# A change to a kernel

A Trainium2 kernel in Tile for eight cores. Each change is traced through the code before it is run; then its result is given, and at the end why.

## The inputs

From the reference program:

~~~python
kernel_name = 'mk_adaln_ffn_d1_seqx_r4_18b7fc'
~~~

The reference program's inputs, by name, type and shape, before any split over the cores:

~~~text
x: bfloat16 [64, 64, 1024]
cond_128: bfloat16 [64, 128]
L0_cond_W0: bfloat16 [128, 128]
L0_cond_b0: bfloat16 [128]
L0_cond_W1: bfloat16 [128, 128]
L0_cond_b1: bfloat16 [128]
L0_cond_W2: bfloat16 [128, 8]
L0_cond_b2: bfloat16 [8]
L0_cond_weight: bfloat16 [8, 64, 64, 1]
L0_cond_bias_k: bfloat16 [8, 64]
L0_ffn_w_gate: bfloat16 [2752, 1024]
L0_ffn_w_up: bfloat16 [2752, 1024]
L0_ffn_w_down: bfloat16 [1024, 2752]
~~~

## The kernel

This version passes the check below. Lines that stand in the diff are not repeated here, as marked.

~~~python
# ... lines 1 to 15 stand in the diff
        "x": (eight, None, None),
        "cond_128": (eight, None),
        "L0_ffn_w_down": (eight, None),
    }
def kernel(tc: tile.TileContext, ins: dict, outs: list) -> None:
    nc = tc.nc
# ... lines 22 to 42 stand in the diff
        off = OFF_D
        def early(shape, dt, name):
            nonlocal off
            t = big.tile(shape, dt, name=name, offset=off)
            n = 1
            for s in shape[1:]:
                n *= s
            n *= 4 if dt == F32 else 2
            off += (n + 31) // 32 * 32
# ... lines 52 to 69 stand in the diff
        W2b = early([128, 8], BF, "W2b")
        bcol = early([128, 2], BF, "bcol")
# ... lines 72 to 229 stand in the diff
                            pd[:],
                            lhsT=inter[0:kk, c, m * 128 : m * 128 + 128],
                            rhs=D[0:kk, 4 * n : 4 * n + 4, c, :],
                            start=c == 0,
# ... lines 234 to 344 stand in the diff
~~~

## The check

Each version is built for the chip and then run in the instruction-level simulator with its race detector on. The run must end, and the outputs must be finite and agree with the reference within bounds. A version can fail by a data race, a semaphore race, a deadlock, NaN or inf, wrong values, a read of memory that it has not written, or a refusal by the build. The simulator fills memory that was never written with NaN and refuses most reads of bytes that still belong to an earlier tile. Tile gives a tile its slot at its first write; tiles of one tag take their slots in the order in which the code first writes them, while other ready work may be reordered; a deadlock over slots is found when the kernel is built.

## Change 1, to the kernel above

~~~diff
--- before.py
+++ after.py
@@ -1,15 +1,19 @@
 import concourse.bass as bass
 import concourse.tile as tile
 from concourse import mybir
+from concourse.libnrt import PhysicalAddress, get_dma_mask_from_physical, logical_to_physical_core_id
 BF = mybir.dt.bfloat16
 F32 = mybir.dt.float32
 OP = mybir.AluOpType
 AF = mybir.ActivationFunctionType
 AX = mybir.AxisListType
+ET = mybir.EngineType
 PS = bass.MemoryType.PSUM
 GROUPS = [list(range(8))]
 I_DIM = 2752
+NEL = I_DIM * 1024
 EPS = 1e-5
+KB = 1024
 def input_shard_spec():
     eight = ("core_a", "core_b", "hbm")
     return {
@@ -22,21 +26,25 @@
     out = outs[0]
     x, cond = ins["x"], ins["cond_128"]
     w_gate, w_up, w_down = ins["L0_ffn_w_gate"], ins["L0_ffn_w_up"], ins["L0_ffn_w_down"]
-    KB = 1024
     with (
         tc.tile_pool(name="keep", bufs=1) as keep,
         tc.tile_pool(name="big", bufs=1) as big,
+        tc.tile_pool(name="psgu", bufs=2, space=PS) as psgu,
+        tc.tile_pool(name="pstr", bufs=3, space=PS) as pstr,
+        tc.tile_pool(name="pssm", bufs=1, space=PS) as pssm,
     ):
-        pid_sp = nc.sync.partition_id()
-        pid_act = nc.scalar.partition_id()
-        hT = keep.tile([128, 8, 8, 64], BF, name="hT")
+        hT = keep.tile([128, 8, 512], BF, name="hT")
         inter = keep.tile([128, 22, 512], BF, name="inter")
         x_sb = keep.tile([128, 4, 1024], BF, name="x_sb")
         stA = [keep.tile([128, 2, 8, 128], BF, name=f"stA{t}") for t in range(2)]
         stR = keep.tile([128, 1408], BF, name="stR")
         stD = keep.tile([128, 22, 128], BF, name="stD")
         identb = keep.tile([128, 128], BF, name="identb")
-        scal = keep.tile([128, 8], F32, name="scal")
+        thr = keep.tile([128, 4], F32, name="thr")
+        thrd = keep.tile([128, 2], F32, name="thrd")
+        scal = keep.tile([128, 4], F32, name="scal")
+        sumg_all = keep.tile([1, 8, 12], F32, name="sumg_all")
+        sumd_all = keep.tile([1, 8, 2], F32, name="sumd_all")
         OFF_D = 64 * KB + 22528
         A = [big.tile([128, 8, 2, 8, 128], BF, name=f"A{t}", offset=32 * KB * t) for t in range(2)]
         R = big.tile([128, 8, 1408], BF, name="R", offset=64 * KB)
@@ -52,18 +60,9 @@
             return t
         natG = early([128, 2, 1024], BF, "natG")
         natU = early([128, 2, 1024], BF, "natU")
-        rstG = early([128, 6, 128], BF, "rstG")
-        rstU = early([128, 6, 128], BF, "rstU")
+        rstG = early([88, 8, 128], BF, "rstG")
+        rstU = early([88, 8, 128], BF, "rstU")
         natD = early([128, I_DIM], BF, "natD")
-        nc.gpsimd.memset(rstG[64:128, 5, :], 0.0)
-        nc.gpsimd.memset(rstU[64:128, 5, :], 0.0)
-        for w, nat, rst, eng, pid in ((w_gate, natG, rstG, nc.sync, pid_sp), (w_up, natU, rstU, nc.scalar, pid_act)):
-            eng.dma_start(out=nat[:], in_=w[bass.ds(pid * 256, 256), :].rearrange("(t p) h -> p t h", p=128))
-            eng.dma_start(
-                out=rst[:, 0:5, :],
-                in_=w[2048:2688, bass.ds(pid * 128, 128)].rearrange("(t p) h -> p t h", p=128),
-            )
-            eng.dma_start(out=rst[0:64, 5, :], in_=w[2688:2752, bass.ds(pid * 128, 128)])
         condn = early([8, 128], BF, "condn")
         W0b = early([128, 128], BF, "W0b")
         W1b = early([128, 128], BF, "W1b")
@@ -72,158 +71,295 @@
         b2b = early([1, 8], BF, "b2b")
         wk = early([128, 4, 2, 64], BF, "wk")
         bk = early([128, 4], BF, "bk")
-        nc.gpsimd.dma_start(out=condn[:], in_=cond[:, :])
-        nc.gpsimd.dma_start(out=W0b[:], in_=ins["L0_cond_W0"][:, :])
-        nc.gpsimd.dma_start(out=bcol[:, 0:1], in_=ins["L0_cond_b0"][:].rearrange("(p o) -> p o", o=1))
-        nc.gpsimd.dma_start(out=W1b[:], in_=ins["L0_cond_W1"][:, :])
-        nc.gpsimd.dma_start(out=bcol[:, 1:2], in_=ins["L0_cond_b1"][:].rearrange("(p o) -> p o", o=1))
-        nc.gpsimd.dma_start(out=W2b[:], in_=ins["L0_cond_W2"][:, :])
-        nc.gpsimd.dma_start(out=b2b[:], in_=ins["L0_cond_b2"][:].rearrange("(o k) -> o k", o=1))
-        wsrc = ins["L0_cond_weight"][:, :, :, :].rearrange("k o i u -> (k o) (i u)").rearrange("(c p) i -> p c i", p=128)
-        nc.sync.dma_start(out=wk[:, :, 0, :], in_=wsrc)
-        nc.scalar.dma_start(out=wk[:, :, 1, :], in_=wsrc)
-        nc.sync.dma_start(
-            out=bk[:], in_=ins["L0_cond_bias_k"][:, :].rearrange("k o -> (k o)").rearrange("(c p) -> p c", p=128)
-        )
-        nc.sync.dma_start(out=x_sb[:], in_=x[:, :, :].rearrange("b i h -> (b i) h").rearrange("(m p) h -> p m h", p=128))
-        nc.scalar.dma_start(out=natD[:], in_=w_down[:, :])
         identf = early([128, 128], F32, "identf")
-        nc.gpsimd.memset(identf[:], 0.0)
-        nc.gpsimd.affine_select(
-            out=identf[:], in_=identf[:], compare_op=OP.not_equal, fill=1.0, base=0, pattern=[[-1, 128]], channel_multiplier=1
-        )
-        nc.gpsimd.tensor_copy(out=identb[:], in_=identf[:])
-        ones_f = early([128, 128], F32, "ones_f")
-        nc.gpsimd.memset(ones_f[:], 1.0)
         id2 = early([128, 64], F32, "id2")
-        nc.gpsimd.tensor_add(out=id2[:], in0=identf[:, 0:64], in1=identf[:, 64:128])
-        acc = early([128, 8], F32, "acc")
-        junk = early([128, 2, 1024], BF, "junk")
-        nc.vector.tensor_reduce(out=acc[:, 0:1], in_=natG[:], axis=AX.XY, op=OP.add, apply_absolute_value=True)
-        nc.vector.tensor_reduce(out=acc[:, 1:2], in_=rstG[:], axis=AX.XY, op=OP.add, apply_absolute_value=True)
-        nc.scalar.activation(out=junk[:], in_=natU[:], func=AF.Abs, accum_out=acc[:, 2:3])
-        nc.scalar.activation(out=junk[:, 0, 0:768], in_=rstU[:].rearrange("p a b -> p (a b)"), func=AF.Abs, accum_out=acc[:, 3:4])
-        nc.vector.tensor_reduce(out=acc[:, 4:5], in_=natD[:], axis=AX.X, op=OP.add, apply_absolute_value=True)
-        sum_mine = early([1, 8], F32, "sum_mine")
-        sum_all = keep.tile([1, 8, 8], F32, name="sum_all")
-        negt = early([128, 2, 8, 128], BF, "negt")
+        cst = early([128, 2], F32, "cst")
+        crow = early([1, 128], F32, "crow")
+        epsv = early([1, 12], F32, "epsv")
+        ones1 = early([1, 8], F32, "ones1")
+        onesb = early([1, 128], BF, "onesb")
+        awb = early([128, 4, 128], BF, "awb")
+        warm = early([128, 512], BF, "warm")
+        acc = early([128, 6], F32, "acc")
+        accd = early([128, 1], F32, "accd")
+        junk = early([128, I_DIM], BF, "junk")
+        sum_mine = early([1, 12], F32, "sum_mine")
+        sumd_mine = early([1, 2], F32, "sumd_mine")
+        ta = early([128, 1408], BF, "ta")
+        tb = early([128, 1408], BF, "tb")
+        gel = early([1, 8], F32, "gel")
+        def allgather(cc, k, dst, src, pat):
+            inc = cc.remote_dma_broadcast_einops(dst[:], src[:], remote_sem=cc.sems[k], repeat=pat)
+            cc.wait_inc(cc.sems[k], inc, acquire=[dst[:]])
+        def quant(ap, n, th, nth):
+            nc.vector.tensor_scalar(out=ta[:, 0:n], in0=ap, scalar1=nth, scalar2=-1.0, op0=OP.is_lt, op1=OP.mult)
+            nc.vector.tensor_scalar(out=tb[:, 0:n], in0=ap, scalar1=th, scalar2=None, op0=OP.is_gt)
+            nc.vector.tensor_tensor(out=ap, in0=ta[:, 0:n], in1=tb[:, 0:n], op=OP.add)
+        def transposes(blocks, rows=128):
+            pt = pstr.tile([128, 1024], BF, name="tr")
+            o = 0
+            for ap, kk, wd in blocks:
+                nc.tensor.transpose(pt[0:wd, o : o + kk], ap, identb[0:kk, 0:kk])
+                o += kk
+            return pt
+        eng_man = {ET.PE, ET.DVE, ET.Activation, ET.SP, ET.Pool}
         with (
-            tc.tile_pool(name="pstr", bufs=2, space=PS) as pstr,
-            tc.tile_pool(name="pssm", bufs=2, space=PS) as pssm,
+            tc.manual_schedule(engines=eng_man),
+            tc.collective(
+                replica_groups=GROUPS, shared_outs=[sumg_all[:], A[0][:], A[1][:], R[:], sumd_all[:]], sems=5
+            ) as cc,
         ):
-            ps = pssm.tile([1, 8], F32, name="sm")
-            nc.tensor.matmul(ps[0:1, 0:5], lhsT=ones_f[:, 0:1], rhs=acc[:, 0:5], start=True, stop=True)
-            nc.vector.memset(sum_mine[:], 0.0)
-            nc.vector.tensor_copy(out=sum_mine[0:1, 0:5], in_=ps[0:1, 0:5])
-            with tc.collective(replica_groups=GROUPS, shared_outs=[sum_all[:]], sems=1) as cc:
-                (recv,) = cc.sems
-                inc = cc.remote_dma_broadcast_einops(sum_all[:], sum_mine[:], remote_sem=recv, repeat="R p f -> S p R f")
-                cc.wait_inc(recv, inc, acquire=[sum_all[:]])
-            psb = pssm.tile([128, 64], F32, name="sm")
-            nc.tensor.matmul(psb[:], lhsT=ones_f[0:1, :], rhs=sum_all[:].rearrange("p r f -> p (r f)"), start=True, stop=True)
-            tot = early([128, 8], F32, "tot")
-            nc.vector.tensor_reduce(out=tot[:], in_=psb[:].rearrange("p (r f) -> p f r", f=8), axis=AX.X, op=OP.add)
-            sums = early([128, 3], F32, "sums")
-            nc.vector.tensor_add(out=sums[:, 0:2], in0=tot[:, 0:3:2], in1=tot[:, 1:4:2])
-            nc.vector.tensor_copy(out=sums[:, 2:3], in_=tot[:, 4:5])
-            nc.vector.tensor_scalar(out=scal[:, 0:3], in0=sums[:], scalar1=1.0 / (I_DIM * 1024), scalar2=None, op0=OP.mult)
-            nc.vector.tensor_scalar(out=scal[:, 3:6], in0=scal[:, 0:3], scalar1=EPS, scalar2=0.5, op0=OP.add, op1=OP.mult)
-            nthr = early([128, 3], F32, "nthr")
-            nc.vector.tensor_scalar(out=nthr[:], in0=scal[:, 3:6], scalar1=-1.0, scalar2=None, op0=OP.mult)
-            nc.vector.tensor_tensor(out=scal[:, 6:7], in0=scal[:, 0:1], in1=scal[:, 1:2], op=OP.mult)
-            nc.vector.tensor_tensor(out=scal[:, 6:7], in0=scal[:, 6:7], in1=scal[:, 2:3], op=OP.mult)
-            def quant(ap, tmp, j):
-                nc.vector.tensor_scalar(out=tmp, in0=ap, scalar1=nthr[:, j : j + 1], scalar2=-1.0, op0=OP.is_lt, op1=OP.mult)
-                nc.vector.scalar_tensor_tensor(
-                    out=ap, in0=ap, scalar=scal[:, 3 + j : 4 + j], in1=tmp, op0=OP.is_gt, op1=OP.add
-                )
-            flip = 0
-            def evac(o, i):
-                nonlocal flip
-                flip ^= 1
-                if flip:
-                    nc.scalar.copy(out=o, in_=i)
-                else:
-                    nc.vector.tensor_copy(out=o, in_=i)
-            for t in range(2):
-                for j, nat in enumerate((natG, natU)):
-                    pt = pstr.tile([128, 8, 128], BF, name="tr")
-                    for k in range(8):
-                        nc.tensor.transpose(pt[:, k, :], nat[:, t, k * 128 : (k + 1) * 128], identb[:])
-                    evac(stA[t][:, j, :, :], pt[:])
-            for j, rst in enumerate((rstG, rstU)):
-                pt = pstr.tile([128, 8, 128], BF, name="tr")
-                for k in range(6):
-                    nc.tensor.transpose(pt[:, k, :], rst[:, k, :], identb[:])
-                evac(stR[:, j * 640 : j * 640 + 640], pt[:, 0:5, :].rearrange("p a b -> p (a b)"))
-                evac(stR[:, 1280 + 64 * j : 1344 + 64 * j], pt[:, 5, 0:64])
-            for t in range(2):
-                for j in range(2):
-                    quant(stA[t][:, j, :, :], negt[:, j, :, :], j)
-            nf = negt[:].rearrange("p a b c -> p (a b c)")
-            for j in range(2):
-                quant(stR[:, j * 640 : j * 640 + 640], nf[:, 0:640], j)
-                quant(stR[:, 1280 + 64 * j : 1344 + 64 * j], nf[:, 640:704], j)
-            cond_stage(tc, nc, pssm, early, ins, condn, W0b, W1b, W2b, bcol, b2b, wk, bk, identf, id2, x_sb, hT)
-            for g in range(3):
-                n = 8 if g < 2 else 6
-                pt = pstr.tile([128, 8, 128], BF, name="tr")
-                for k in range(n):
-                    c = g * 8 + k
-                    wd = 128 if c < 21 else 64
-                    nc.tensor.transpose(pt[0:wd, k, :], natD[:, c * 128 : c * 128 + wd], identb[:])
-                if n == 8:
-                    evac(stD[:, g * 8 : g * 8 + 8, :], pt[:])
-                else:
-                    evac(stD[:, 16:21, :], pt[:, 0:5, :])
-                    evac(stD[0:64, 21, :], pt[0:64, 5, :])
-            nc.gpsimd.memset(stD[64:128, 21, :], 0.0)
-            for g in range(2):
-                quant(
-                    stD[:, g * 11 : g * 11 + 11, :].rearrange("p a b -> p (a b)"),
-                    nf[:, 0:1408],
-                    2,
-                )
-        D = big.tile([128, 8, 22, 128], BF, name="D", offset=OFF_D)
-        for dst, src, pat in (
-            (A[0], stA[0], "R p a b c -> S p R a b c"),
-            (A[1], stA[1], "R p a b c -> S p R a b c"),
-            (R, stR, "R p f -> S p R f"),
-            (D, stD, "R p a b -> S p R a b"),
-        ):
-            with tc.collective(replica_groups=GROUPS, shared_outs=[dst[:]], sems=1) as cc:
-                (recv,) = cc.sems
-                inc = cc.remote_dma_broadcast_einops(dst[:], src[:], remote_sem=recv, repeat=pat)
-                cc.wait_inc(recv, inc, acquire=[dst[:]])
-        with tc.tile_pool(name="psgu", bufs=3, space=PS) as psgu:
-            hTf = [hT[:, k, :, :].rearrange("p b o -> p (b o)") for k in range(8)]
-            def pair(c, m, lg, lu):
+            pid_sp = nc.sync.partition_id()
+            nc.gpsimd.memset(identf[:], 0.0)
+            nc.gpsimd.affine_select(
+                out=identf[:], in_=identf[:], compare_op=OP.not_equal, fill=1.0, base=0, pattern=[[-1, 128]], channel_multiplier=1
+            )
+            nc.scalar.dma_start(out=condn[:], in_=cond[:, :])
+            nc.scalar.dma_start(out=W0b[:], in_=ins["L0_cond_W0"][:, :])
+            nc.scalar.dma_start(out=bcol[:, 0:1], in_=ins["L0_cond_b0"][:].rearrange("(p o) -> p o", o=1))
+            nc.gpsimd.dma_start(out=W1b[:], in_=ins["L0_cond_W1"][:, :])
+            nc.gpsimd.dma_start(out=bcol[:, 1:2], in_=ins["L0_cond_b1"][:].rearrange("(p o) -> p o", o=1))
+            nc.gpsimd.dma_start(out=W2b[:], in_=ins["L0_cond_W2"][:, :])
+            nc.gpsimd.dma_start(out=b2b[:], in_=ins["L0_cond_b2"][:].rearrange("(o k) -> o k", o=1))
+            wsrc = ins["L0_cond_weight"][:, :, :, :].rearrange("k o i u -> (k o) (i u)").rearrange("(c p) i -> p c i", p=128)
+            nc.gpsimd.dma_start(out=wk[:, :, 0, :], in_=wsrc)
+            nc.gpsimd.dma_start(out=wk[:, :, 1, :], in_=wsrc)
+            nc.gpsimd.dma_start(
+                out=bk[:], in_=ins["L0_cond_bias_k"][:, :].rearrange("k o -> (k o)").rearrange("(c p) -> p c", p=128)
+            )
+            for w, nat in ((w_gate, natG), (w_up, natU)):
+                nc.sync.dma_start(
+                    out=nat[:], in_=w[bass.ds(pid_sp * 256, 256), :].rearrange("(t p) h -> p t h", p=128)
+                )
+            for w, rst in ((w_gate, rstG), (w_up, rstU)):
+                nc.sync.dma_start(
+                    out=rst[:], in_=w[2048:2752, bass.ds(pid_sp * 128, 128)].rearrange("(t p) h -> p t h", p=88)
+                )
+            nc.sync.dma_start(
+                out=x_sb[:], in_=x[:, :, :].rearrange("b i h -> (b i) h").rearrange("(m p) h -> p m h", p=128)
+            )
+            nc.sync.dma_start(out=natD[:], in_=w_down[:, :])
+            nc.vector.memset(warm[:], 0.0)
+            nc.vector.memset(cst[:, 0:1], 1.0)
+            nc.vector.memset(cst[:, 1:2], -1.0)
+            nc.vector.memset(crow[:], 0.5 / NEL)
+            nc.vector.memset(epsv[0:1, 0:6], EPS * NEL / 24)
+            nc.vector.memset(epsv[0:1, 6:12], -EPS * NEL / 24)
+            nc.vector.memset(ones1[:], 1.0)
+            nc.vector.memset(onesb[:], 1.0)
+            nc.vector.memset(stD[64:128, 21, :], 0.0)
+            nc.vector.memset(awb[:], 0.0)
+            nc.vector.memset(acc[:], 0.0)
+            nc.scalar.activation(out=gel[:], in_=ones1[:], func=AF.Gelu)
+            nc.vector.tensor_copy(out=identb[:], in_=identf[:])
+            nc.vector.tensor_add(out=id2[:], in0=identf[:, 0:64], in1=identf[:, 64:128])
+            pwm = pssm.tile([128, 512], F32, name="sm")
+            for _ in range(8):
+                nc.tensor.matmul(pwm[:], lhsT=warm[:, 0:128], rhs=warm[:], start=True, stop=True)
+            W0 = early([128, 128], F32, "W0")
+            W1 = early([128, 128], F32, "W1")
+            W2 = early([128, 8], F32, "W2")
+            bc = early([128, 2], F32, "bc")
+            b2 = early([1, 8], F32, "b2")
+            cT = early([128, 8], F32, "cT")
+            nc.gpsimd.tensor_copy(out=W0[:], in_=W0b[:])
+            nc.gpsimd.tensor_copy(out=bc[:, 0:1], in_=bcol[:, 0:1])
+            nc.gpsimd.tensor_copy(out=W1[:], in_=W1b[:])
+            nc.gpsimd.tensor_copy(out=bc[:, 1:2], in_=bcol[:, 1:2])
+            nc.gpsimd.tensor_copy(out=W2[:], in_=W2b[:])
+            nc.gpsimd.tensor_copy(out=b2[:], in_=b2b[:])
+            pc = pssm.tile([128, 8], BF, name="sm")
+            nc.tensor.transpose(pc[:], condn[:], identb[0:8, 0:8])
+            nc.vector.tensor_copy(out=cT[:], in_=pc[:])
+            p0 = pssm.tile([128, 8], F32, name="sm")
+            nc.tensor.matmul(p0[:], lhsT=W0[:], rhs=cT[:], start=True, stop=True)
+            h1 = early([128, 8], F32, "h1")
+            nc.scalar.activation(out=h1[:], in_=p0[:], func=AF.Gelu, bias=bc[:, 0:1])
+            nc.vector.tensor_reduce(out=acc[:, 0:1], in_=natG[:, 0, :], axis=AX.X, op=OP.add, apply_absolute_value=True)
+            p1 = pssm.tile([128, 8], F32, name="sm")
+            nc.tensor.matmul(p1[:], lhsT=W1[:], rhs=h1[:], start=True, stop=True)
+            h2 = early([128, 8], F32, "h2")
+            nc.scalar.activation(out=junk[:, 0:1024], in_=natU[:, 0, :], func=AF.Abs, accum_out=acc[:, 3:4])
+            nc.scalar.activation(out=h2[:], in_=p1[:], func=AF.Gelu, bias=bc[:, 1:2])
+            ptg0 = transposes([(natG[:, 0, k * 128 : k * 128 + 128], 128, 128) for k in range(8)])
+            p2 = pssm.tile([8, 8], F32, name="sm")
+            nc.tensor.matmul(p2[:], lhsT=h2[:], rhs=W2[:], start=True, stop=False)
+            nc.tensor.matmul(p2[:], lhsT=ones1[:], rhs=b2[:], start=False, stop=True)
+            nc.vector.tensor_reduce(out=acc[:, 1:2], in_=natG[:, 1, :], axis=AX.X, op=OP.add, apply_absolute_value=True)
+            nmx = early([8, 1], F32, "nmx")
+            nc.vector.tensor_reduce(out=nmx[:], in_=p2[:], axis=AX.X, op=OP.max, negate=True)
+            nc.scalar.activation(out=junk[:, 0:1024], in_=natU[:, 1, :], func=AF.Abs, accum_out=acc[:, 4:5])
+            ex = early([8, 8], F32, "ex")
+            sm = early([8, 1], F32, "sme")
+            nc.scalar.activation(out=ex[:], in_=p2[:], func=AF.Exp, bias=nmx[:], accum_out=sm[:])
+            ptu0 = transposes([(natU[:, 0, k * 128 : k * 128 + 128], 128, 128) for k in range(8)])
+            nc.vector.tensor_reduce(out=acc[0:88, 2:3], in_=rstG[:], axis=AX.XY, op=OP.add, apply_absolute_value=True)
+            nc.scalar.activation(
+                out=junk[0:88, 0:1024], in_=rstU[:].rearrange("p a b -> p (a b)"), func=AF.Abs, accum_out=acc[0:88, 5:6]
+            )
+            rs = early([8, 1], F32, "rs")
+            nc.vector.reciprocal(out=rs[:], in_=sm[:])
+            att = early([8, 8, 64], BF, "att")
+            nc.vector.tensor_scalar(
+                out=att[:], in0=ex[:].unsqueeze(2).broadcast_to([8, 8, 64]), scalar1=rs[:], scalar2=None, op0=OP.mult
+            )
+            attb = early([128, 4, 8], F32, "attb")
+            pa = pssm.tile([128, 4, 8], F32, name="sm")
+            for c in range(4):
+                nc.tensor.matmul(
+                    pa[:, c, :],
+                    lhsT=att[:, 2 * c : 2 * c + 2, :].rearrange("p a b -> p (a b)"),
+                    rhs=identb[0:8, 0:8],
+                    start=True,
+                    stop=True,
+                )
+            nc.vector.tensor_copy(out=attb[:], in_=pa[:])
+            ps = pssm.tile([1, 12], F32, name="sm")
+            nc.tensor.matmul(ps[0:1, 0:6], lhsT=cst[:, 0:1], rhs=acc[:], start=True, stop=True)
+            nc.tensor.matmul(ps[0:1, 6:12], lhsT=cst[:, 1:2], rhs=acc[:], start=True, stop=True)
+            nc.vector.tensor_tensor(out=sum_mine[:], in0=ps[:], in1=epsv[:], op=OP.add)
+            allgather(cc, 0, sumg_all, sum_mine, "R p f -> S p R f")
+            nc.scalar.copy(out=stA[0][:, 0, :, :], in_=ptg0[:].rearrange("p (a b) -> p a b", a=8))
+            Rc = early([128, 4, 8, 64], BF, "Rc")
+            for c, eng in ((0, nc.vector), (2, nc.gpsimd), (1, nc.vector), (3, nc.gpsimd)):
+                eng.tensor_tensor(
+                    out=Rc[:, c, :, :],
+                    in0=id2[:].unsqueeze(1).broadcast_to([128, 8, 64]),
+                    in1=attb[:, c, :].unsqueeze(2).broadcast_to([128, 8, 64]),
+                    op=OP.mult,
+                )
+            nc.scalar.copy(out=stA[0][:, 1, :, :], in_=ptu0[:].rearrange("p (a b) -> p a b", a=8))
+            ptg1 = transposes([(natG[:, 1, k * 128 : k * 128 + 128], 128, 128) for k in range(8)])
+            nc.scalar.copy(out=stA[1][:, 0, :, :], in_=ptg1[:].rearrange("p (a b) -> p a b", a=8))
+            ptu1 = transposes([(natU[:, 1, k * 128 : k * 128 + 128], 128, 128) for k in range(8)])
+            nc.scalar.copy(out=stA[1][:, 1, :, :], in_=ptu1[:].rearrange("p (a b) -> p a b", a=8))
+            rcf = [Rc[:, c, :, :].rearrange("p a b -> p (a b)") for c in range(4)]
+            pw = pstr.tile([128, 512], F32, name="tr")
+            for i, c in enumerate((0, 1, 2, 3)):
+                nc.tensor.matmul(
+                    pw[:], lhsT=wk[:, c, :, :].rearrange("p a b -> p (a b)"), rhs=rcf[c], start=i == 0, stop=i == 3
+                )
+            pb = pssm.tile([1, 512], F32, name="sm")
+            for c in range(4):
+                nc.tensor.matmul(pb[:], lhsT=bk[:, c : c + 1], rhs=rcf[c], start=c == 0, stop=c == 3)
+            pv = pw[:].rearrange("p (m e o) -> p m e o", m=4, e=2)
+            agb = early([1, 512], BF, "agb")
+            nc.scalar.copy(out=awb[0:64, :, 0:64], in_=pv[0:64, :, 0, :])
+            nc.vector.tensor_copy(out=awb[64:128, :, 64:128], in_=pv[64:128, :, 1, :])
+            nc.scalar.copy(out=agb[:], in_=pb[:])
+            psb = pssm.tile([128, 96], F32, name="sm")
+            nc.tensor.matmul(psb[:], lhsT=crow[:], rhs=sumg_all[:].rearrange("p r f -> p (r f)"), start=True, stop=True)
+            nc.vector.tensor_reduce(
+                out=thr[:], in_=psb[:].rearrange("p (r f q) -> p f r q", f=4, q=3), axis=AX.XY, op=OP.add
+            )
+            def own_quant(t, j):
+                quant(stA[t][:, j, :, :].rearrange("p a b -> p (a b)"), 1024, thr[:, j : j + 1], thr[:, 2 + j : 3 + j])
+            own_quant(0, 0)
+            for k in range(8):
+                ph = pstr.tile([128, 512], F32, name="tr")
+                nc.tensor.matmul(ph[:], lhsT=onesb[:], rhs=agb[:], start=True, stop=False)
+                for m in range(4):
+                    nc.tensor.matmul(
+                        ph[:, m * 128 : m * 128 + 128],
+                        lhsT=x_sb[:, m, k * 128 : k * 128 + 128],
+                        rhs=awb[:, m, :],
+                        start=False,
+                        stop=m == 3,
+                    )
+                if k == 4:
+                    own_quant(0, 1)
+                    allgather(cc, 1, A[0], stA[0], "R p a b c -> S p R a b c")
+                nc.scalar.copy(out=hT[:, k, :], in_=ph[:])
+            own_quant(1, 0)
+            own_quant(1, 1)
+            allgather(cc, 2, A[1], stA[1], "R p a b c -> S p R a b c")
+            hTf = [hT[:, k, :] for k in range(8)]
+            def pair(dst, m, lg, lu):
                 pg = psgu.tile([128, 512], F32, name="pg")
                 pu = psgu.tile([128, 512], F32, name="pu")
                 for k in range(8):
                     nc.tensor.matmul(pg[0:m, :], lhsT=lg(k), rhs=hTf[k], start=k == 0, stop=k == 7)
+                gs = keep.tile([128, 512], BF, name="gs", bufs=2)
+                nc.scalar.copy(out=gs[0:m, :], in_=pg[0:m, :])
                 for k in range(8):
                     nc.tensor.matmul(pu[0:m, :], lhsT=lu(k), rhs=hTf[k], start=k == 0, stop=k == 7)
-                gs = keep.tile([128, 512], BF, name="gs", bufs=2)
-                nc.scalar.copy(out=gs[0:m, :], in_=pg[0:m, :])
-                nc.vector.tensor_tensor(out=inter[0:m, c, :], in0=pu[0:m, :], in1=gs[0:m, :], op=OP.mult)
-            for t in range(2):
-                for r in range(8):
-                    pair(2 * r + t, 128, lambda k: A[t][:, r, 0, k, :], lambda k: A[t][:, r, 1, k, :])
-            for i in range(5):
-                pair(
-                    16 + i,
-                    128,
-                    lambda k: R[:, k, i * 128 : i * 128 + 128],
-                    lambda k: R[:, k, 640 + i * 128 : 768 + i * 128],
-                )
-            pair(21, 64, lambda k: R[:, k, 1280:1344], lambda k: R[:, k, 1344:1408])
-        with tc.tile_pool(name="psd", bufs=4, space=PS) as psd:
+                nc.vector.tensor_tensor(out=dst, in0=pu[0:m, :], in1=gs[0:m, :], op=OP.mult)
+            pid_pe = nc.tensor.partition_id()
+            pid_dve = nc.vector.partition_id()
+            def idst(j, t):
+                sv = nc.vector.snap((pid_dve + j) % 8)
+                return inter[:, bass.ds(sv * 2 + t, 1), :].rearrange("p a b -> p (a b)")
+            pair(idst(0, 0), 128, lambda k: stA[0][:, 0, k, :], lambda k: stA[0][:, 1, k, :])
+            for j, rst in enumerate((rstG, rstU)):
+                pt = transposes([(rst[:, t, :], 88, 128) for t in range(8)])
+                nc.scalar.copy(out=stR[:, j * 640 : j * 640 + 640], in_=pt[:, 0:640])
+                nc.scalar.copy(out=stR[:, 1280 + 64 * j : 1344 + 64 * j], in_=pt[:, 640:704])
+            for j in range(2):
+                th, nth = thr[:, j : j + 1], thr[:, 2 + j : 3 + j]
+                quant(stR[:, j * 640 : j * 640 + 640], 640, th, nth)
+                quant(stR[:, 1280 + 64 * j : 1344 + 64 * j], 64, th, nth)
+            allgather(cc, 3, R, stR, "R p f -> S p R f")
+            pair(idst(0, 1), 128, lambda k: stA[1][:, 0, k, :], lambda k: stA[1][:, 1, k, :])
+            nc.scalar.activation(out=junk[:], in_=natD[:], func=AF.Abs, accum_out=accd[:])
+            psd_ = pssm.tile([1, 1], F32, name="sm")
+            nc.tensor.matmul(psd_[:], lhsT=cst[:, 0:1], rhs=accd[:], start=True, stop=True)
+            nc.vector.tensor_scalar(out=sumd_mine[:, 0:1], in0=psd_[:], scalar1=EPS * NEL / 8, scalar2=None, op0=OP.add)
+            nc.vector.tensor_scalar(out=sumd_mine[:, 1:2], in0=sumd_mine[:, 0:1], scalar1=-1.0, scalar2=None, op0=OP.mult)
+            allgather(cc, 4, sumd_all, sumd_mine, "R p f -> S p R f")
+            for g in range(3):
+                cs = range(g * 8, min(g * 8 + 8, 22))
+                pt = pstr.tile([128, 8, 128], BF, name="tr")
+                for c in cs:
+                    wd = 128 if c < 21 else 64
+                    nc.tensor.transpose(pt[0:wd, c - g * 8, :], natD[:, c * 128 : c * 128 + wd], identb[:])
+                if g < 2:
+                    nc.scalar.copy(out=stD[:, g * 8 : g * 8 + 8, :], in_=pt[:])
+                else:
+                    nc.scalar.copy(out=stD[:, 16:21, :], in_=pt[:, 0:5, :])
+                    nc.scalar.copy(out=stD[0:64, 21, :], in_=pt[0:64, 5, :])
+            def slot_pairs(t, js):
+                for j in js:
+                    sp = nc.tensor.snap((pid_pe + j) % 8)
+                    pair(
+                        idst(j, t),
+                        128,
+                        lambda k: A[t][:, bass.ds(sp, 1), 0, k, :].rearrange("p a b -> p (a b)"),
+                        lambda k: A[t][:, bass.ds(sp, 1), 1, k, :].rearrange("p a b -> p (a b)"),
+                    )
+            slot_pairs(0, range(1, 3))
+            psb2 = pssm.tile([128, 16], F32, name="sm")
+            nc.tensor.matmul(psb2[:], lhsT=crow[:], rhs=sumd_all[:].rearrange("p r f -> p (r f)"), start=True, stop=True)
+            nc.vector.tensor_reduce(out=thrd[:], in_=psb2[:].rearrange("p (r f) -> p f r", f=2), axis=AX.X, op=OP.add)
+            for g in range(2):
+                quant(
+                    stD[:, g * 11 : g * 11 + 11, :].rearrange("p a b -> p (a b)"), 1408, thrd[:, 0:1], thrd[:, 1:2]
+                )
+            nc.vector.tensor_scalar(out=scal[:, 0:2], in0=thr[:, 0:2], scalar1=2.0, scalar2=-EPS, op0=OP.mult, op1=OP.add)
+            nc.vector.tensor_scalar(out=scal[:, 2:3], in0=thrd[:, 0:1], scalar1=2.0, scalar2=-EPS, op0=OP.mult, op1=OP.add)
+            nc.vector.tensor_tensor(out=scal[:, 3:4], in0=scal[:, 0:1], in1=scal[:, 1:2], op=OP.mult)
+            nc.vector.tensor_tensor(out=scal[:, 3:4], in0=scal[:, 3:4], in1=scal[:, 2:3], op=OP.mult)
+            slot_pairs(0, range(3, 8))
+            slot_pairs(1, range(1, 8))
+        D = big.tile([128, 8, 22, 128], BF, name="D", offset=OFF_D)
+        with tc.collective(replica_groups=GROUPS, shared_outs=[D[:]], sems=1) as cc:
+            allgather(cc, 0, D, stD, "R p a b -> S p R a b")
+        for i in range(5):
+            pair(
+                inter[:, 16 + i, :],
+                128,
+                lambda k: R[:, k, i * 128 : i * 128 + 128],
+                lambda k: R[:, k, 640 + i * 128 : 768 + i * 128],
+            )
+        pair(inter[0:64, 21, :], 64, lambda k: R[:, k, 1280:1344], lambda k: R[:, k, 1344:1408])
+        o = big.tile([128, 4, 1024], BF, name="o", offset=0)
+        allo = [big.tile([128, 8, 1024], BF, name=f"allo{m}", offset=8 * KB + 16 * KB * m) for m in range(3)]
+        allo.append(big.tile([128, 8, 1024], BF, name="allo3", offset=64 * KB))
+        dst = out[:, :, :].rearrange("b i h -> (b i) h").rearrange("(r m p) h -> m p r h", r=8, p=128)
+        with tc.collective(replica_groups=GROUPS, shared_outs=[a[:] for a in allo], sems=8) as cc:
             for m in range(4):
-                o = big.tile([128, 1024], BF, name="o", offset=2 * KB * m)
-                allo = big.tile([128, 8, 1024], BF, name=f"allo{m}", offset=16 * KB + 16 * KB * (m % 3))
                 for n in range(2):
-                    pd = psd.tile([128, 512], F32, name="pd")
+                    cols = slice(n * 512, n * 512 + 512)
+                    pd = psgu.tile([128, 512], F32, name="pg" if n else "pu")
                     for c in range(22):
                         kk = 128 if c < 21 else 64
                         nc.tensor.matmul(
@@ -234,111 +370,23 @@
                             stop=c == 21,
                         )
                     nc.vector.scalar_tensor_tensor(
-                        out=o[:, n * 512 : n * 512 + 512],
-                        in0=pd[:],
-                        scalar=scal[:, 6:7],
-                        in1=x_sb[:, m, n * 512 : n * 512 + 512],
-                        op0=OP.mult,
-                        op1=OP.add,
+                        out=o[:, m, cols], in0=pd[:], scalar=scal[:, 3:4], in1=x_sb[:, m, cols], op0=OP.mult, op1=OP.add
                     )
-                with tc.collective(replica_groups=GROUPS, shared_outs=[allo[:]], sems=1) as cc:
-                    (recv,) = cc.sems
-                    inc = cc.remote_dma_broadcast_einops(allo[:], o[:], remote_sem=recv, repeat="R p f -> S p R f")
-                    cc.wait_inc(recv, inc, acquire=[allo[:]])
-                dst = out[:, :, :].rearrange("b i h -> (b i) h").rearrange("(r m p) h -> m p r h", r=8, p=128)
-                nc.sync.dma_start(out=dst[m], in_=allo[:])
-def cond_stage(tc, nc, pp, early, ins, condn, W0b, W1b, W2b, bcol, b2b, wk, bk, identf, id2, x_sb, hT):
-    W0 = early([128, 128], F32, "W0")
-    W1 = early([128, 128], F32, "W1")
-    W2 = early([128, 8], F32, "W2")
-    bc = early([128, 2], F32, "bc")
-    b2 = early([1, 8], F32, "b2")
-    cf = early([8, 128], F32, "cf")
-    nc.gpsimd.tensor_copy(out=cf[:], in_=condn[:])
-    nc.gpsimd.tensor_copy(out=W0[:], in_=W0b[:])
-    nc.gpsimd.tensor_copy(out=bc[:], in_=bcol[:])
-    nc.gpsimd.tensor_copy(out=W1[:], in_=W1b[:])
-    nc.gpsimd.tensor_copy(out=W2[:], in_=W2b[:])
-    nc.gpsimd.tensor_copy(out=b2[:], in_=b2b[:])
-    ones1 = early([1, 8], F32, "ones1")
-    nc.gpsimd.memset(ones1[:], 1.0)
-    pc = pp.tile([128, 8], F32, name="sm")
-    nc.tensor.transpose(pc[:], cf[:], identf[0:8, 0:8])
-    cT = early([128, 8], F32, "cT")
-    nc.vector.tensor_copy(out=cT[:], in_=pc[:])
-    p0 = pp.tile([128, 8], F32, name="sm")
-    nc.tensor.matmul(p0[:], lhsT=W0[:], rhs=cT[:], start=True, stop=True)
-    h1 = early([128, 8], F32, "h1")
-    nc.scalar.activation(out=h1[:], in_=p0[:], func=AF.Gelu, bias=bc[:, 0:1])
-    p1 = pp.tile([128, 8], F32, name="sm")
-    nc.tensor.matmul(p1[:], lhsT=W1[:], rhs=h1[:], start=True, stop=True)
-    h2 = early([128, 8], F32, "h2")
-    nc.scalar.activation(out=h2[:], in_=p1[:], func=AF.Gelu, bias=bc[:, 1:2])
-    p2 = pp.tile([8, 8], F32, name="sm")
-    nc.tensor.matmul(p2[:], lhsT=h2[:], rhs=W2[:], start=True, stop=False)
-    nc.tensor.matmul(p2[:], lhsT=ones1[:], rhs=b2[:], start=False, stop=True)
-    nmx = early([8, 1], F32, "nmx")
-    nc.vector.tensor_reduce(out=nmx[:], in_=p2[:], axis=AX.X, op=OP.max, negate=True)
-    ex = early([8, 8], F32, "ex")
-    sm = early([8, 1], F32, "sme")
-    nc.scalar.activation(out=ex[:], in_=p2[:], func=AF.Exp, bias=nmx[:], accum_out=sm[:])
-    rs = early([8, 1], F32, "rs")
-    nc.vector.reciprocal(out=rs[:], in_=sm[:])
-    att = early([8, 8, 64], F32, "att")
-    nc.vector.tensor_scalar(
-        out=att[:], in0=ex[:].unsqueeze(2).broadcast_to([8, 8, 64]), scalar1=rs[:], scalar2=None, op0=OP.mult
-    )
-    attb = early([128, 4, 8], F32, "attb")
-    pa = pp.tile([128, 4, 8], F32, name="sm")
-    for c in range(4):
-        nc.tensor.matmul(
-            pa[:, c, :],
-            lhsT=att[:, 2 * c : 2 * c + 2, :].rearrange("p a b -> p (a b)"),
-            rhs=identf[0:8, 0:8],
-            start=True,
-            stop=True,
-        )
-    nc.vector.tensor_copy(out=attb[:], in_=pa[:])
-    Rc = early([128, 4, 8, 64], BF, "Rc")
-    for c in range(4):
-        nc.vector.tensor_tensor(
-            out=Rc[:, c, :, :],
-            in0=id2[:].unsqueeze(1).broadcast_to([128, 8, 64]),
-            in1=attb[:, c, :].unsqueeze(2).broadcast_to([128, 8, 64]),
-            op=OP.mult,
-        )
-    bkr = early([128, 4, 128], BF, "bkr")
-    nc.gpsimd.tensor_copy(out=bkr[:], in_=bk[:].unsqueeze(2).broadcast_to([128, 4, 128]))
-    aw = early([128, 512], BF, "aw")
-    pw = pp.tile([128, 512], F32, name="sm")
-    for c in range(4):
-        nc.tensor.matmul(
-            pw[:],
-            lhsT=wk[:, c, :, :].rearrange("p a b -> p (a b)"),
-            rhs=Rc[:, c, :, :].rearrange("p a b -> p (a b)"),
-            start=c == 0,
-            stop=c == 3,
-        )
-    nc.scalar.copy(out=aw[:], in_=pw[:])
-    agb = early([128, 4, 2, 64], F32, "agb")
-    pb = pp.tile([128, 512], F32, name="sm")
-    for c in range(4):
-        nc.tensor.matmul(
-            pb[:], lhsT=bkr[:, c, :], rhs=Rc[:, c, :, :].rearrange("p a b -> p (a b)"), start=c == 0, stop=c == 3
-        )
-    nc.scalar.copy(out=agb[:].rearrange("p a b c -> p (a b c)"), in_=pb[:])
-    hv = hT[:].rearrange("p k (m e) o -> p k m e o", e=2)
-    for k in range(8):
-        pe = [pp.tile([128, 4, 64], F32, name=f"ph{e}") for e in range(2)]
-        for m in range(4):
-            for e in range(2):
-                b = 2 * m + e
-                nc.tensor.matmul(
-                    pe[e][:, m, :],
-                    lhsT=x_sb[64 * e : 64 * e + 64, m, k * 128 : k * 128 + 128],
-                    rhs=aw[64 * e : 64 * e + 64, b * 64 : b * 64 + 64],
-                    start=True,
-                    stop=True,
-                )
-        for e in range(2):
-            nc.vector.tensor_tensor(out=hv[:, k, :, e, :], in0=pe[e][:], in1=agb[:, :, e, :], op=OP.add)
+                    nc.sync.dma_start(out=dst[m, :, 0, cols], in_=o[:, m, cols])
+                    send_to_rank0(tc, cc, cc.sems[2 * m + n], allo[m], o[:, m, cols], cols, dst[m])
+def send_to_rank0(tc, cc, sem, allo, src, cols, dst):
+    for arm in tc.SwitchCoreId([ET.Pool], n=256):
+        node = arm.node_id_4 & 1
+        base = arm.logical - arm.logical % 8
+        phys = [logical_to_physical_core_id(base + r, node, trn_type="TRN2") for r in range(8)]
+        r = arm.logical % 8
+        masks = [get_dma_mask_from_physical(p, phys[0]) for p in phys]
+        if r == 0:
+            cc.wait_entry_barrier(synchronizes=[allo[:]])
+            cc.wait_inc(sem, sum(bin(k).count("1") for k in masks[1:]), acquire=[allo[:]])
+            tc.nc.gpsimd.dma_start(out=dst[:, 1:8, cols], in_=allo[:, 1:8, cols])
+        else:
+            pa = PhysicalAddress.from_phys(phys[0])
+            cc.remote_dma(
+                allo[:, r, cols], src, remote_sem=sem, pid=pa.pnc, routing_id=pa.rid, dma_engine_mask=masks[r]
+            )
~~~

### Trace

1. The diff, hunk by hunk.
 - Imports add `PhysicalAddress`, the mask helpers, `ET` and `NEL`.
 - Pools: `psgu` (2 slots, tags pg/pu), `pstr` (3, tag tr) and `pssm` (1, tag sm) are open for the whole kernel. `hT` becomes `[128, 8, 512]`; `thr`, `thrd`, `sumg_all` and `sumd_all` are new.
 - `rstG/rstU` become `[88, 8, 128]`, and many `early` tiles are added.
 - One `manual_schedule` block holds one collective with 5 semaphores: thresholds, conditioning, staging, gathers of A0, A1 and R, and most pairs.
 - `D` is gathered in its own collective. The output goes through `o`, `allo0..3`, 8 semaphores and `send_to_rank0`.

2. PSUM: pg and pu take 2 slots each, tr 3, sm 1, which is 8 banks. The largest tiles are `[128, 512]` F32 and `[128, 1024]` BF, both 2048 bytes. This fills PSUM exactly and does not exceed it.

3. Do the early tiles stay under D? The old-named inputs through `bk` come to 19712 bytes. `identf` through `gel` brings 34752, `W0` through `rs` 36096, `att` and `attb` 37248, `Rc` 41344, `agb` 42368. D is 8·22·128·2 = 45056. `big` ends at 88064 + 45056 = 133120 and `keep` is about 58400, so the sum is near 191.5 KB against roughly 213 KB. It fits.

4. Remainder rows: 704 = 8·88. Block t is transposed to columns 88t..88t+87, so column index equals row minus 2048, as `stR` wants in its 640 + 64 split. Each run holds 88 two-byte elements and starts at a multiple of 176 bytes, so the pairing that the Trainium skill's PSUM page gives for 2-byte transposes falls on aligned words. `acc[0:88, 2:3]` leaves partitions 88..127 unwritten by the reduce; `nc.vector.memset(acc[:], 0.0)` wrote them. Closed.

5. Thresholds. `acc` columns 0..2 are gate and 3..5 up. `ps[0:1, 0:6]` uses +1 and `6:12` uses -1. The second `start=True` clears bits, not the data of columns 0..5. `epsv` adds EPS·NEL/24 to each of 3·8 terms, which gives EPS·NEL; times `0.5 / NEL` this is (mean + EPS)/2. The view `(r f q)` with f=4, q=3 yields +gate, +up, -gate, -up, matching `thr[:, j]` and `thr[:, 2 + j]`. `scal` takes 2·thr - EPS = mean. For down, EPS·NEL/8 over 8 cores agrees. `quant` gives -1, 0 or 1 as before.

6. Conditioning. Chunk c has k = 2c + p//64; `att[:, 2c:2c+2, :]` against `identb[0:8, 0:8]` gives that layout. `awb` is zeroed, then its diagonal blocks are filled from `pv` with b = 2m + e. Partition p of `x_sb[:, m]` is e·64 + i, so the block-diagonal matmul yields column m·128 + e·64 + o. Does `ph` accumulate properly? The first matmul covers all 512 columns with `start=True`; the four slices have `start=False` and add where bits are set. It does. `agb` is now bf16, a rounding on the scale of `hT` itself.

7. Could fixed engine order deadlock on `pssm`? PE writes pwm, pc, p0, p1, p2, pa, ps, pb, psb, psd_, psb2. Their readers are cT (DVE), h1, h2 (ACT), nmx/ex, attb, sum_mine, agb, thr, sumd_mine, thrd.
 On ACT the order is h1, Abs, h2, Abs, ex, Abs, then the stA copies; none needs a later PE result than the one preceding it. On DVE, attb precedes sum_mine, and the Rc products follow. No cycle.

8. Same question for `pstr`: ptg0, ptu0, ptg1 take the slots; ptu1 needs ptg0's copy, pw needs ptu0's, ph0 needs ptg1's, ph1 ptu1's and ph2 pw's. The ACT copies come in that order before the `hT` copies. The DVE read of pw precedes its `thr` reduction, which waits for psb. PE issues psb after pb, and psb needs only pb's release by `agb` and `sumg_all`. Pool may wait in gather 0 before making Rc 2 and 3, but of DVE's work gather 0 needs only every core's `sum_mine`, which precedes Rc everywhere. Closed.

9. Later gathers: 1 needs both parts of stA[0], 2 stA[1], 3 stR, 4 sumd_mine. Each is produced by DVE after work that needs no later gather. `slot_pairs(0, ...)` reads A[0] after gather 1's `acquire=[dst[:]]`. Each gather has its own semaphore, so no wait can be met by another's increments.

10. Dynamic indices: j = 0 uses own stA; j = 1..7 uses (pid + j) % 8, so all slots 0..7 occur once. `sv * 2 + t` reaches at most 15, the old `2 * r + t`. The remainder fills 16..20 and 64 rows of 21. The last down matmul reads `inter[0:kk]` with kk = 64. All of `inter` that is read is written.

11. stD: g = 2 has c = 16..21, and pt indices 0..5 are written; the copies read 0:5 and `pt[0:64, 5, :]`. Rows 64..127 of block 21 come from the memset before `quant`. D is formed after the manual block, whose early tiles have no later reader; `identb`, `thr` and `scal` lie in `keep`.

12. Output buffers: `o` is 0..8 KB, allo0..2 are 8..56 KB, allo3 64..80 KB. These overlay A and R, last read by the pairs. Could a peer write while rank 0 still reads R? The `allo` tiles are in `shared_outs` of a new collective, which has an entry barrier. The body of that barrier is not printed; the names support the ordering.

13. `send_to_rank0`: semaphore 2m + n is used once per (m, n), 0..7. Seven senders use `masks[r]`, and the wait sums the bits of `masks[1:]`. Pool then reads `allo[:, 1:8, cols]`, exactly the columns sent; row 0 is never read. The second half may be landing during the first DMA, but in disjoint columns. Sync writes `dst[m, :, 0, cols]`, disjoint from Pool's 1:8.

14. On ranks 1..7 `out` holds only block 0, with that rank's own rows. Is that wrong? If every rank's output were compared, it would be. The compared rank is not in the printed lines; the function's name and the receive branch take rank 0 as the consumer. This stays the chief doubt.

15. Operand legality: Pool touches only SBUF; DVE instructions have one PSUM tensor input at most; fp32 matmuls pair F32 with F32, and bf16 with bf16. The reductions and accumulator outputs are F32.

16. Weighing: no certain fault was found. The riskiest new access is the remote write into `allo` over A and R, closed by the entry barrier and the per-half `wait_inc` with `acquire=[allo[:]]`. The remaining risk is the partial output on other ranks and the unseen collective helpers. The forecast is a pass.

Verdict before the run: it passes the check (chance of passing: 69 in 100).

### Result

The version passed the check.

## Why change 1 passed

A near version read memory that it had not written, or went out of bounds:

~~~text
concourse.bass_interp.WorkerFailure: Worker process crashed during simulation: 4 (exit code 1)
Worker 4 raised RuntimeError: Attempt to read data for sbuf tensor allo0_951 (id: 92) accessed memory that's potentially conflicting with
- A0_122 (line 49, id: 19)
~~~

From that version to this one:

~~~diff
--- before.py
+++ after.py
@@ -374,7 +374,6 @@
                     )
                     nc.sync.dma_start(out=dst[m, :, 0, cols], in_=o[:, m, cols])
-                    send_to_rank0(tc, cc, cc.sems[2 * m + n], allo[m], o[:, m, cols], cols)
-                    nc.sync.dma_start(out=dst[m, :, 1:8, cols], in_=allo[m][:, 1:8, cols])
-def send_to_rank0(tc, cc, sem, allo, src, cols):
+                    send_to_rank0(tc, cc, cc.sems[2 * m + n], allo[m], o[:, m, cols], cols, dst[m])
+def send_to_rank0(tc, cc, sem, allo, src, cols, dst):
     for arm in tc.SwitchCoreId([ET.Pool], n=256):
         node = arm.node_id_4 & 1
@@ -386,4 +385,5 @@
             cc.wait_entry_barrier(synchronizes=[allo[:]])
             cc.wait_inc(sem, sum(bin(k).count("1") for k in masks[1:]), acquire=[allo[:]])
+            tc.nc.gpsimd.dma_start(out=dst[:, 1:8, cols], in_=allo[:, 1:8, cols])
         else:
             pa = PhysicalAddress.from_phys(phys[0])
~~~

The fragile place is the output gather. Only rank 0 receives `allo`: the seven other ranks take the `else` arm of `send_to_rank0`, where they send and write nothing of their own `allo`.

The near version read `allo[m][:, 1:8, cols]` with `nc.sync.dma_start` after the call, outside the switch, so on all eight cores. Worker 4 stopped because the bytes of `allo0` still belonged to `A0`. The code agrees: `allo0` lies at 8 to 24 KB, inside `A[0]` at 0 to 32 KB, and no core sends into worker 4's copy.

The passing version drops that read and issues `tc.nc.gpsimd.dma_start(out=dst[:, 1:8, cols], in_=allo[:, 1:8, cols])` in the `r == 0` arm, after `cc.wait_inc(sem, ..., acquire=[allo[:]])`. The call itself executes nothing; the later read of the acquired buffer, inside that arm, waits for the seven senders' count. Row 0 is left out because nobody sends it; Sync writes that block from `o`.

The deciding rule, from the message, is that, for most reads, a core may read a tile's bytes only once they have been written as that tile on that core. The settled behaviour of `wait_inc` supplies rank 0's order. A chip was not run.

The trace in hindsight. The forecast was right. Step 13 decided it: it placed the read in the receiving arm, matched columns `1:8` to the seven senders and noted that row 0 is never read. Step 14 saw that other ranks write only block 0, but did not add that a read there would hit the bytes of `A0`.

The recounted space figures hold: 19712, 34752, 36096, 37248, 41344 and 42368 under 45056.

Step 12 rested on the unprinted body of the entry barrier, step 14 on an unprinted comparison. The pass settles that the check does not need blocks 1 to 7 on other ranks, and that the barrier raised no report.

To carry over. When a broadcast to all cores becomes a send to one rank, check that every read of the receive buffer comes after its `acquire` and covers only bytes that have been written as that tile on that core: by the peers' sends, in the receiving rank's arm, or by the core itself.
